# Two-layer recurrence: shorter start-up (bias split, initial state and loads moved between engines) and the last layer-1 input projection issued in two pieces

A Trainium2 kernel in raw Bass, reviewed for correctness before it was run.

## The reference

~~~python
import numpy as np
import jax
import jax.numpy as jnp
def _softmax(x, axis=-1):
    return jax.nn.softmax(x, axis=axis)
def _gelu(x):
    return jax.nn.gelu(x, approximate=True)
def _silu(x):
    return jax.nn.silu(x)
def _sigmoid(x):
    return jax.nn.sigmoid(x)
def _layernorm(x, axis=-1, eps=1e-05):
    m = jnp.mean(x, axis=axis, keepdims=True)
    v = jnp.var(x, axis=axis, keepdims=True)
    return (x - m) / jnp.sqrt(v + eps)
def _scatter_add(tgt, idx, src, axis=0):
    return tgt.at[idx].add(src)
def _segment_sum(src, seg, n):
    return jax.ops.segment_sum(src, seg, n)
kernel_name = 'mk_cond_resid_d2_seqx_r8_c2f0b0'
def setup_inputs(seed: int=0):
    np.random.seed(seed)
    _w = jnp.asarray
    def _rec_inputs():
        import jax
        import jax.numpy as jnp
        _rk = jax.random.key(seed)
        x = -0.000125 + 0.9999 * jax.random.normal(jax.random.fold_in(_rk, 1), (32, 128, 128), jnp.float32)
        _lenS = 128 - jax.random.randint(jax.random.fold_in(_rk, 7), (32,), 0, max(1, 128 // 4) + 1, jnp.int32)
        _lenS2 = 128 - jax.random.randint(jax.random.fold_in(_rk, 8), (32,), 0, max(1, 128 // 4) + 1, jnp.int32)
        cond_1024 = -0.00493535 + 1.00056 * jax.random.normal(jax.random.fold_in(_rk, 11), (32, 128), jnp.float32)
        return (x, cond_1024)
    x, cond_1024 = _rec_inputs()
    def _L0_cond_setup():
        import jax, jax.numpy as jnp
        import numpy as np
        import math
        N, T, D, H = (64, 64, 128, 128)
        key = jax.random.key(seed)
        k1, k2, k3, k4 = jax.random.split(key, 4)
        x = jax.random.normal(k1, (N, T, D), dtype=jnp.float32)
        h0 = jax.random.normal(k2, (N, H), dtype=jnp.float32)
        Wx = jax.random.normal(k3, (D, 4 * H), dtype=jnp.float32) / math.sqrt(D)
        Wh = jax.random.normal(k4, (H, 4 * H), dtype=jnp.float32) / math.sqrt(H)
        b = jnp.zeros((4 * H,), dtype=jnp.float32)
        return {'x': x, 'h0': h0, 'Wx': Wx, 'Wh': Wh, 'b': b}
    _L0_cond_all = _L0_cond_setup()
    _L0_cond_in = {k: v for k, v in _L0_cond_all.items() if k in ('Wx', 'Wh', 'b')}
    del _L0_cond_all
    def _L1_cond_setup():
        import jax, jax.numpy as jnp
        from jax import lax
        import numpy as np
        B, T, U = (64, 64, 128)
        key = jax.random.key(seed)
        k1, k2, k3 = jax.random.split(key, 3)
        x = jax.random.normal(k1, (B, T, U), dtype=jnp.float32)
        h0 = jax.random.normal(k2, (B, U), dtype=jnp.float32)
        limit = float(np.sqrt(6.0 / (2 * U + 2 * U)))
        weight = jax.random.uniform(k3, (2 * U, 2 * U), minval=-limit, maxval=limit, dtype=jnp.float32)
        bias = jnp.zeros((2 * U,), dtype=jnp.float32)
        return {'x': x, 'h0': h0, 'weight': weight, 'bias': bias}
    _L1_cond_all = _L1_cond_setup()
    _L1_cond_in = {k: v for k, v in _L1_cond_all.items() if k in ('weight', 'bias')}
    del _L1_cond_all
    return {'x': x, 'cond_1024': cond_1024, 'L0_cond_Wx': _L0_cond_in['Wx'], 'L0_cond_Wh': _L0_cond_in['Wh'], 'L0_cond_b': _L0_cond_in['b'], 'L1_cond_weight': _L1_cond_in['weight'], 'L1_cond_bias': _L1_cond_in['bias']}
def reference(x, cond_1024, L0_cond_Wx, L0_cond_Wh, L0_cond_b, L1_cond_weight, L1_cond_bias):
    import jax
    import jax.numpy as jnp
    def _L0_cond_ref(x, h0, Wx, Wh, b):
        import jax, jax.numpy as jnp
        import numpy as np
        import math
        N, T, D, H = (64, 64, 128, 128)
        Hdim = h0.shape[1]
        xW = jnp.einsum('ntd,dg->ntg', x, Wx) + b
        def step(carry, xw_t):
            prev_h, prev_c = carry
            a = xw_t + prev_h @ Wh
            i = jax.nn.sigmoid(a[:, :Hdim])
            f = jax.nn.sigmoid(a[:, Hdim:2 * Hdim])
            o = jax.nn.sigmoid(a[:, 2 * Hdim:3 * Hdim])
            g = jnp.tanh(a[:, 3 * Hdim:])
            next_c = f * prev_c + i * g
            next_h = o * jnp.tanh(next_c)
            return ((next_h, next_c), next_h)
        c0 = jnp.zeros_like(h0)
        _, hs = jax.lax.scan(step, (h0, c0), jnp.swapaxes(xW, 0, 1))
        return jnp.swapaxes(hs, 0, 1)
    def _L1_cond_ref(x, h0, weight, bias):
        import jax, jax.numpy as jnp
        from jax import lax
        import numpy as np
        B, T, U = (64, 64, 128)
        units = h0.shape[-1]
        def step(h, xt):
            cell_inputs = jnp.concatenate([xt, h], axis=-1)
            m = cell_inputs @ weight + bias
            g_act = m[:, :units]
            c_act = m[:, units:]
            c = jnp.tanh(c_act)
            g = jax.nn.sigmoid(g_act + 1.0)
            h_new = g * h + (1.0 - g) * c
            return (h_new, h_new)
        xs = jnp.swapaxes(x, 0, 1)
        _, ys = lax.scan(step, h0, xs)
        return jnp.swapaxes(ys, 0, 1)
    x = x + _L0_cond_ref(x, cond_1024, L0_cond_Wx, L0_cond_Wh, L0_cond_b)
    x = x + _L1_cond_ref(x, cond_1024, L1_cond_weight, L1_cond_bias)
    return x
_drawn_inputs = setup_inputs
def setup_inputs(seed=0):
    import zlib
    import numpy as np
    out = dict(_drawn_inputs(seed))
    spreads = {'L0_cond_b': (0.0, 0.1), 'L1_cond_bias': (0.0, 0.1)}
    factors = {}
    for name, (base, spread) in spreads.items():
        noise = np.random.default_rng([zlib.crc32(name.encode()), seed]).standard_normal(out[name].shape)
        drawn = base * np.exp(spread * noise) if base else spread * noise
        out[name] = jnp.asarray(drawn.astype(out[name].dtype))
    for name, factor in factors.items():
        out[name] = (out[name] * factor).astype(out[name].dtype)
    return out
~~~

## The kernel before

This version passed the check below.

~~~python
import concourse.bass as bass
from concourse import mybir
from contextlib import ExitStack
F32 = mybir.dt.float32
BF16 = mybir.dt.bfloat16
ALU = mybir.AluOpType
ACT = mybir.ActivationFunctionType
P = 128
N = 32
T = 128
GS = 4
GROUPS = T // GS
RING = 2 * GS
BODY = 2 * RING
QUADRANT = 32
SPLIT_STAGES = 4
ONE_ROW = 3 * QUADRANT
LAG = GS
GATE_I, GATE_F, GATE_O, GATE_G = range(4)
NG = 4
IFG = (GATE_I, GATE_F, GATE_G)
SIGMOIDS = 3
def two_layer_recurrence(nc, x, h_first, wx, wh, b0, w1, b1, out):
    x_g = x.rearrange("n (g t) d -> g t n d", t=GS)
    out_g = out.rearrange("n (g t) d -> g t n d", t=GS)
    ctx = ExitStack()
    with ctx:
        def sb(name, shape, dt=F32):
            return ctx.enter_context(nc.sbuf_tensor(name, shape, dt))
        def bank(name):
            return ctx.enter_context(nc.psum_tensor(name, [P, 512], F32))
        def sem(name):
            return ctx.enter_context(nc.semaphore(name))
        x_rows = sb("x_rows", [P, 2, P])
        cond_rows = sb("cond_rows", [N, P])
        wx_raw = sb("wx_raw", [P, NG * P])
        wh_raw = sb("wh_raw", [P, NG * P])
        w1_raw = sb("w1_raw", [P, 2, 2 * P])
        bias_rows = sb("bias_rows", [P, P])
        wx_s = sb("wx_s", [P, NG, P])
        w1x_s = sb("w1x_s", [P, 2, P])
        wh_rest = sb("wh_rest", [P, NG * P])
        wh_part = sb("wh_part", [P, 3, NG * P], BF16)
        w1h_rest = sb("w1h_rest", [P, 2 * P])
        w1h_part = sb("w1h_part", [P, 3, 2 * P], BF16)
        bias_rest = sb("bias_rest", [P, P])
        bias_lhs = sb("bias_lhs", [P, P], BF16)
        pick_sum = sb("pick_sum", [P, NG + 2])
        pick = sb("pick", [P, NG + 2], BF16)
        ident = sb("ident", [P, P])
        xT = sb("xT", [P, 2, GS, N])
        x1T = sb("x1T", [P, 2, GS, N])
        hT = sb("hT", [P, RING, N])
        h_rest = sb("h_rest", [P, 2, N])
        h_low = sb("h_low", [P, 2, N], BF16)
        sumT = sb("sumT", [P, GS, N])
        acts = sb("acts", [P, 2, (NG + 1) * N])
        acts_blank = sb("acts_blank", [P, 1])
        pair = sb("pair", [P, 2 * N])
        tanh_c = sb("tanh_c", [P, 2, N])
        acts1 = sb("acts1", [P, RING, 4, N])
        pair1 = sb("pair1", [P, 2, N])
        u_rest = sb("u_rest", [P, 2, N])
        u_low = sb("u_low", [P, 2, N], BF16)
        out_rows = sb("out_rows", [P, 2, P])
        a0 = [bank(f"a0_{i}") for i in range(2)]
        ao = [bank(f"ao_{i}") for i in range(2)]
        a1 = [bank(f"a1_{i}") for i in range(2)]
        turned_ps = bank("turned_ps")
        xT_ps, out_ps = turned_ps[:, 0:P], turned_ps[:, P:2 * P]
        cell_ps = bank("cell_ps")
        x_in = [sem(f"x_in{i}") for i in range(2)]
        cond_in = sem("cond_in")
        wx_in, wh_in, w1_in, b_in = sem("wx_in"), sem("wh_in"), sem("w1_in"), sem("b_in")
        out_stored = [sem(f"out_stored{i}") for i in range(2)]
        ident_zero, ident_ready = sem("ident_zero"), sem("ident_ready")
        rows_zero = sem("rows_zero")
        wx_ready = sem("wx_ready")
        weights_split = sem("weights_split")
        pick_step, pick_ready = sem("pick_step"), sem("pick_ready")
        bias_step, bias_ready = sem("bias_step"), sem("bias_ready")
        cond_turned = sem("cond_turned")
        ifg_summed, o_summed = sem("ifg_summed"), sem("o_summed")
        ifg_ready, o_ready = sem("ifg_ready"), sem("o_ready")
        pair_ready, cell_ready, tanh_c_ready = sem("pair_ready"), sem("cell_ready"), sem("tanh_c_ready")
        h_ready = sem("h_ready")
        a1_summed, acts1_ready = sem("a1_summed"), sem("acts1_ready")
        h_rest_ready, h_low_ready = sem("h_rest_ready"), sem("h_low_ready")
        pair1_ready = sem("pair1_ready")
        u_ready, u_rest_ready, u_low_ready = sem("u_ready"), sem("u_rest_ready"), sem("u_low_ready")
        blank_ready = sem("blank_ready")
        x_turned, xT_ready, x1_ready = sem("x_turned"), sem("xT_ready"), sem("x1_ready")
        sum_ready, out_turned, out_ready = sem("sum_ready"), sem("out_turned"), sem("out_ready")
        block = ctx.enter_context(nc.Block())
        def load_biases(eng, b, row):
            eng.wait_ge(rows_zero, 1)
            for q in range(3):
                r = QUADRANT * q + row
                eng.dma_start(bias_rows[r:r + b.shape[0] // P, :],
                              b.rearrange("(g n) -> g n", n=P)).then_inc(b_in, 16)
        def upper(ap):
            return ap.bitcast(BF16).rearrange("p (n two) -> p n two", two=2)[:, :, 1]
        def u_of(j):
            return acts1[:, (j + 1) % RING, 2, :]
        def a0_group(c):
            return a0[c][:, 0:GS * 3 * N].rearrange("p (t g n) -> p t g n", t=GS, g=3)
        def ao_group(c):
            return ao[c][:, 0:GS * N].rearrange("p (t n) -> p t n", t=GS)
        def a0_step(j):
            o = (j % GS) * 3 * N
            return a0[j // GS % 2][:, o:o + 3 * N]
        def ao_step(j):
            o = (j % GS) * N
            return ao[j // GS % 2][:, o:o + N]
        def a1_step(j):
            o = (j % GS) * 2 * N
            return a1[j // GS % 2][:, o:o + 2 * N]
        def place(j):
            return j // GS, j // GS % 2, j % GS
        def schedule(eng, body):
            body(0, True, False)
            with eng.Fori(BODY, T - BODY, BODY) as s0:
                body(s0, False, False)
            body(T - BODY, False, True)
        @block.gpsimd
        def _(pool):
            nc.gpsimd.memset(bias_rows[:, :], 0.0).then_inc(rows_zero, 1)
            nc.gpsimd.memset(ident[:, :], 0.0).then_inc(ident_zero, 1)
            pool.wait_ge(ident_zero, 1)
            nc.gpsimd.affine_select(out=ident[:, :], in_=ident[:, :], compare_op=ALU.not_equal, fill=1.0,
                                    base=0, pattern=[[-1, P]], channel_multiplier=1).then_inc(ident_ready, 1)
            nc.gpsimd.memset(bias_lhs[:, :], 1.0).then_inc(bias_step, 1)
            pool.wait_ge(b_in, 16 * 6)
            pool.wait_ge(bias_step, 1)
            nc.gpsimd.tensor_copy(bias_lhs[0:3 * QUADRANT, :],
                                  bias_rows[0:3 * QUADRANT, :]).then_inc(bias_step, 1)
            pool.wait_ge(bias_step, 2)
            nc.gpsimd.tensor_tensor(bias_rest[0:2 * QUADRANT, :], bias_rows[0:2 * QUADRANT, :],
                                    bias_lhs[0:2 * QUADRANT, :], ALU.subtract).then_inc(bias_step, 1)
            pool.wait_ge(bias_step, 3)
            nc.gpsimd.tensor_copy(bias_lhs[0:2 * QUADRANT, :],
                                  bias_rest[0:2 * QUADRANT, :]).then_inc(bias_step, 1)
            pool.wait_ge(bias_step, 4)
            nc.gpsimd.tensor_tensor(bias_rest[0:QUADRANT, :], bias_rest[0:QUADRANT, :],
                                    bias_lhs[0:QUADRANT, :], ALU.subtract).then_inc(bias_step, 1)
            pool.wait_ge(bias_step, 5)
            nc.gpsimd.tensor_copy(bias_lhs[0:QUADRANT, :], bias_rest[0:QUADRANT, :]).then_inc(bias_ready, 1)
        @block.sync
        def _(sp):
            def load_x(g, slot):
                sp.dma_start(x_rows[:, slot, :], x_g[g]).then_inc(x_in[slot], 16)
            def store_out(g, slot):
                sp.dma_start(out_g[g], out_rows[:, slot, :]).then_inc(out_stored[slot], 16)
            load_x(0, 0)
            sp.dma_start(wx_raw[:, :], wx).then_inc(wx_in, 16)
            load_biases(sp, b0, 0)
            load_x(1, 1)
            sp.dma_start(w1_raw[:, :, :], w1.rearrange("(h k) n -> k h n", h=2)).then_inc(w1_in, 16)
            sp.wait_ge(x_turned, GS)
            load_x(2, 0)
            def group(g, slot, load, store):
                if load:
                    sp.wait_ge(x_turned, (g + 2) * GS)
                    load_x(g + 3, 1 - slot)
                if store:
                    sp.wait_ge(out_ready, (g - 1) * GS)
                    store_out(g - 2, slot)
            for slot in range(2):
                group(slot, slot, True, False)
            with sp.Fori(1, GROUPS // 2 - 2) as pair:
                for slot in range(2):
                    group(pair * 2 + slot, slot, True, True)
            for g in range(GROUPS - 4, GROUPS):
                group(g, g % 2, g + 3 < GROUPS, True)
            for g in range(GROUPS, GROUPS + 2):
                sp.wait_ge(out_ready, GS * (g - 1))
                store_out(g - 2, g % 2)
            for c in range(2):
                sp.wait_ge(out_stored[c], 16 * GROUPS // 2)
        @block.tensor
        def _(pe):
            def turn_x(slot):
                nc.tensor.transpose(xT_ps, x_rows[:, slot, :], ident[:, :]).then_inc(x_turned, GS)
            def bias0(c, start=True):
                nc.tensor.matmul(a0_group(c), bias_lhs[:, :],
                                 pick[:, 1:NG].unsqueeze(1).unsqueeze(3).to_broadcast([P, GS, 3, N]),
                                 start=start, stop=False, skip_group_check=True)
                nc.tensor.matmul(ao_group(c), bias_lhs[:, :],
                                 pick[:, 0:1].unsqueeze(1).to_broadcast([P, GS, N]),
                                 start=start, stop=False, skip_group_check=True)
            def project0(c, q, start=False):
                nc.tensor.matmul(ao_group(c) if q == GATE_O else a0_group(c)[:, :, IFG.index(q), :],
                                 wx_s[:, q, :], xT[:, c, :, :], start=start, stop=False, skip_group_check=True)
            def bias1(c):
                nc.tensor.matmul(a1[c][:, 0:GS * 2 * N].rearrange("p (t g n) -> p t g n", t=GS, g=2),
                                 bias_lhs[:, :],
                                 pick[:, NG:NG + 2].unsqueeze(1).unsqueeze(3).to_broadcast([P, GS, 2, N]),
                                 start=True, stop=False, skip_group_check=True)
            def project1(c, q):
                nc.tensor.matmul(a1[c][:, 0:GS * 2 * N].rearrange("p (t g n) -> p t g n", t=GS, g=2)[:, :, q, :],
                                 w1x_s[:, q, :], x1T[:, c, :, :], start=False, stop=False,
                                 skip_group_check=True)
            PRODUCTS = ((0, 1, 2), (0, 1), (0,))
            def layer0(s, j):
                prev = (j - 1) % RING
                moving = (upper(hT[:, prev, :]), upper(h_rest[:, prev % 2, :]), h_low[:, prev % 2, :])
                def products(part, gates, weights=None):
                    for q in gates:
                        o = IFG.index(q) * N if q != GATE_O else 0
                        to = ao_step(j) if q == GATE_O else a0_step(j)[:, o:o + N]
                        for w in weights or PRODUCTS[part]:
                            mm = nc.tensor.matmul(to, wh_part[:, w, q * P:(q + 1) * P], moving[part],
                                                  start=False, stop=(part == 2), skip_group_check=True)
                    return mm
                pe.wait_ge(h_ready, s + 1)
                products(0, IFG)
                pe.wait_ge(h_rest_ready, s + 1)
                products(1, IFG)
                products(0, (GATE_O,), weights=(0, 1))
                pe.wait_ge(h_low_ready, s + 1)
                products(2, IFG).then_inc(ifg_summed, 1)
                products(0, (GATE_O,), weights=(2,))
                products(1, (GATE_O,))
                products(2, (GATE_O,)).then_inc(o_summed, 1)
            def layer1(part, r, j):
                prev = (j - 1) % RING
                moving = (upper(u_of(prev)), upper(u_rest[:, prev % 2, :]), u_low[:, prev % 2, :])[part]
                pe.wait_ge((u_ready, u_rest_ready, u_low_ready)[part], r + 1)
                for q in range(2):
                    for w in PRODUCTS[part]:
                        mm = nc.tensor.matmul(a1_step(j)[:, q * N:(q + 1) * N],
                                              w1h_part[:, w, q * P:(q + 1) * P], moving,
                                              start=False, stop=(part == 2), skip_group_check=True)
                if part == 2:
                    mm.then_inc(a1_summed, 1)
            pe.wait_ge(ident_ready, 1)
            pe.wait_ge(cond_in, 16)
            nc.tensor.transpose(cell_ps[:, 0:N], cond_rows[:, :], ident[0:N, 0:N]).then_inc(cond_turned, 1)
            pe.wait_ge(x_in[0], 16)
            turn_x(0)
            pe.wait_ge(wx_ready, 1)
            pe.wait_ge(xT_ready, GS)
            for q in range(NG):
                project0(0, q, start=q in (GATE_I, GATE_O))
            pe.wait_ge(bias_ready, 1)
            pe.wait_ge(pick_ready, 1)
            bias0(0, start=False)
            pe.wait_ge(weights_split, SPLIT_STAGES)
            def body(s0, first, last):
                for j in range(BODY):
                    s, (m, c, k) = s0 + j, place(j)
                    other = (c + 1) % 2
                    more = not (last and m == BODY // GS - 1)
                    two = not (first and m == 0)
                    r, l = s - LAG, (j - LAG) % RING
                    layer0(s, j)
                    if k == 0 and two:
                        if first and m == 1:
                            pe.wait_ge(weights_split, 2 * SPLIT_STAGES)
                        pe.wait_ge(x1_ready, s)
                        project1(other, 0)
                        project1(other, 1)
                    if k == 1:
                        bias1(c)
                        if more:
                            pe.wait_ge(x_in[other], 2 * s0 + 16 * ((m + 1) // 2 + 1))
                            turn_x(other)
                    if k == 2 and more:
                        pe.wait_ge(xT_ready, s - 2 + 2 * GS)
                        project0(other, GATE_I)
                    if k == 3 and more:
                        project0(other, GATE_G)
                    if two:
                        layer1(0, r, l)
                    if k == 1 and more:
                        bias0(other)
                    if k == 2 and more:
                        project0(other, GATE_F)
                    if k == 3 and more:
                        project0(other, GATE_O)
                    if two:
                        layer1(1, r, l)
                        layer1(2, r, l)
                    if k == 2 and not (first and m < 2):
                        pe.wait_ge(sum_ready, s - 2 - GS)
                        nc.tensor.transpose(out_ps, sumT[:, :, :].rearrange("p t n -> p (t n)"),
                                            ident[:, :]).then_inc(out_turned, GS)
            schedule(pe, body)
            pe.wait_ge(x1_ready, T)
            project1(1, 0)
            project1(1, 1)
            for k in range(GS):
                for part in range(3):
                    layer1(part, T - LAG + k, GS + k)
            for g in range(GROUPS, GROUPS + 2):
                pe.wait_ge(sum_ready, GS * (g - 1))
                if g > GROUPS:
                    pe.wait_ge(out_ready, GS * (g - 2))
                nc.tensor.transpose(out_ps, sumT[:, :, :].rearrange("p t n -> p (t n)"),
                                    ident[:, :]).then_inc(out_turned, GS)
        @block.scalar
        def _(act):
            def copy_xT(c, count):
                act.wait_ge(x_turned, count)
                nc.scalar.activation(xT[:, c, :, :].rearrange("p t n -> p (t n)"), xT_ps,
                                     ACT.Copy).then_inc(xT_ready, GS)
            def copy_out(c, count, stored):
                act.wait_ge(out_turned, count)
                if stored is not None:
                    act.wait_ge(out_stored[c], stored)
                nc.scalar.activation(out_rows[:, c, :], out_ps, ACT.Copy).then_inc(out_ready, GS)
            def layer0(s, j):
                act.wait_ge(ifg_summed, s + 1)
                nc.scalar.activation(acts[:, j % 2, N:NG * N], a0_step(j),
                                     ACT.Tanh).then_inc(ifg_ready, 1)
                act.wait_ge(o_summed, s + 1)
                nc.scalar.activation(acts[:, j % 2, 0:N], ao_step(j), ACT.Tanh).then_inc(o_ready, 1)
                act.wait_ge(cell_ready, 2 * s + 1)
                nc.scalar.activation(tanh_c[:, j % 2, :], cell_ps[:, (j % 2) * N:(j % 2 + 1) * N], ACT.Tanh,
                                     scale=0.5).then_inc(tanh_c_ready, 1)
            def layer1(r, j):
                b = j % RING
                act.wait_ge(a1_summed, r + 1)
                nc.scalar.activation(acts1[:, b, 0:4:3, :], a1_step(j).rearrange("p (g n) -> p g n", g=2),
                                     ACT.Tanh)
                nc.scalar.activation(acts1[:, b, 1, :], a1_step(j)[:, 0:N], ACT.Tanh,
                                     scale=-1.0).then_inc(acts1_ready, 1)
            act.dma_start(wh_raw[:, :], wh).then_inc(wh_in, 16)
            act.dma_start(cond_rows[:, :], h_first).then_inc(cond_in, 16)
            load_biases(act, b1, NG)
            act.wait_ge(blank_ready, 1)
            nc.scalar.activation(acts_blank[:, :], acts_blank[:, :], ACT.Tanh)
            copy_xT(0, GS)
            act.wait_ge(wx_in, 16)
            nc.scalar.activation(wx_s[:, 0:SIGMOIDS, :].rearrange("p g n -> p (g n)"), wx_raw[:, 0:SIGMOIDS * P],
                                 ACT.Copy, scale=0.5)
            nc.scalar.activation(wx_s[:, GATE_G, :], wx_raw[:, GATE_G * P:NG * P], ACT.Copy).then_inc(wx_ready, 1)
            def body(s0, first, last):
                for j in range(BODY):
                    s, (m, c, k) = s0 + j, place(j)
                    layer0(s, j)
                    if not (first and m == 0):
                        layer1(s - LAG, (j - LAG) % RING)
                    if k == 1 and not (last and m == BODY // GS - 1):
                        copy_xT((c + 1) % 2, s - 1 + 2 * GS)
                    if k == 3 and not (first and m < 2):
                        before = 2 * s0 + 16 * (m // 2 - 1)
                        copy_out(c, s - 3 - GS, None if first else before)
            schedule(act, body)
            for k in range(GS):
                layer1(T - LAG + k, GS + k)
            for g in range(GROUPS, GROUPS + 2):
                copy_out(g % 2, GS * (g - 1), 16 * (g // 2 - 1))
        @block.vector
        def _(dve):
            steps = [0]
            def then(ins):
                steps[0] += 1
                ins.then_inc(pick_step, 1)
                dve.wait_ge(pick_step, steps[0])
            def layer0_products(s, j):
                b = j % 2
                dve.wait_ge(ifg_ready, s + 1)
                nc.vector.scalar_tensor_tensor(out=pair[:, :], in0=acts[:, b, N:3 * N], scalar=1.0,
                                               in1=acts[:, b, 3 * N:5 * N], op0=ALU.add,
                                               op1=ALU.mult).then_inc(pair_ready, 1)
            def layer0_cell(s, j):
                dve.wait_ge(pair_ready, s + 1)
                for cell in (cell_ps[:, j % 2 * N:(j % 2 + 1) * N], acts[:, (j + 1) % 2, NG * N:(NG + 1) * N]):
                    nc.vector.scalar_tensor_tensor(out=cell, in0=pair[:, N:2 * N], scalar=0.5,
                                                   in1=pair[:, 0:N], op0=ALU.mult,
                                                   op1=ALU.add).then_inc(cell_ready, 1)
            def layer0_state(s, j):
                dve.wait_ge(tanh_c_ready, s + 1)
                nc.vector.scalar_tensor_tensor(out=hT[:, j % RING, :], in0=acts[:, j % 2, 0:N], scalar=1.0,
                                               in1=tanh_c[:, j % 2, :], op0=ALU.add,
                                               op1=ALU.mult).then_inc(h_ready, 1)
            def split_h(s, j):
                dve.wait_ge(h_ready, s + 2)
                nc.vector.tensor_tensor(h_rest[:, j % 2, :], hT[:, j % RING, :], upper(hT[:, j % RING, :]),
                                        ALU.subtract).then_inc(h_rest_ready, 1)
                dve.wait_ge(h_rest_ready, s + 2)
                nc.vector.tensor_tensor(h_low[:, j % 2, :], h_rest[:, j % 2, :], upper(h_rest[:, j % 2, :]),
                                        ALU.subtract).then_inc(h_low_ready, 1)
            def layer1(r, j):
                b = j % RING
                dve.wait_ge(acts1_ready, r + 1)
                nc.vector.scalar_tensor_tensor(out=pair1[:, :, :], in0=acts1[:, b, 0:2, :], scalar=1.0,
                                               in1=acts1[:, b, 2:4, :], op0=ALU.add,
                                               op1=ALU.mult).then_inc(pair1_ready, 1)
                dve.wait_ge(pair1_ready, r + 1)
                nc.vector.scalar_tensor_tensor(out=u_of(j), in0=pair1[:, 0, :], scalar=0.5,
                                               in1=pair1[:, 1, :], op0=ALU.mult,
                                               op1=ALU.add).then_inc(u_ready, 1)
                split_u_high(r, j)
            def split_u_high(r, j):
                dve.wait_ge(u_ready, r + 2)
                nc.vector.tensor_tensor(u_rest[:, j % 2, :], u_of(j), upper(u_of(j)),
                                        ALU.subtract).then_inc(u_rest_ready, 1)
            def split_u_low(r, j):
                dve.wait_ge(u_rest_ready, r + 2)
                nc.vector.tensor_tensor(u_low[:, j % 2, :], u_rest[:, j % 2, :], upper(u_rest[:, j % 2, :]),
                                        ALU.subtract).then_inc(u_low_ready, 1)
            def add_layer0(c, t0, t1):
                return nc.vector.scalar_tensor_tensor(
                    out=x1T[:, c, t0:t1, :].rearrange("p t n -> p (t n)"),
                    in0=hT[:, c * GS + t0:c * GS + t1, :].rearrange("p t n -> p (t n)"), scalar=0.5,
                    in1=xT[:, c, t0:t1, :].rearrange("p t n -> p (t n)"), op0=ALU.mult, op1=ALU.add)
            def add_layer1(c, count):
                dve.wait_ge(u_ready, count + 1)
                runs = [(0, GS)] if c == 0 else [(0, GS - 1), (GS - 1, GS)]
                for t0, t1 in runs:
                    j = c * GS + t0 + 1
                    ins = nc.vector.scalar_tensor_tensor(
                        out=sumT[:, t0:t1, :], in0=acts1[:, j % RING:j % RING + t1 - t0, 2, :], scalar=0.5,
                        in1=x1T[:, c, t0:t1, :], op0=ALU.mult, op1=ALU.add)
                ins.then_inc(sum_ready, GS)
            def split_weights(stage, parts, rest, raw, runs, done):
                dve.wait_ge(weights_split, done) if done else None
                if stage == 0:
                    for a, b, factor in runs:
                        ins = nc.vector.tensor_scalar(parts[:, 0, a:b], raw[:, a:b], factor, None, ALU.mult)
                elif stage == 1:
                    for a, b, factor in runs:
                        ins = nc.vector.scalar_tensor_tensor(out=rest[:, a:b], in0=raw[:, a:b], scalar=factor,
                                                             in1=parts[:, 0, a:b], op0=ALU.mult,
                                                             op1=ALU.subtract)
                elif stage == 2:
                    ins = nc.vector.tensor_copy(parts[:, 1, :], rest[:, :])
                else:
                    ins = nc.vector.tensor_tensor(parts[:, 2, :], rest[:, :], parts[:, 1, :], ALU.subtract)
                ins.then_inc(weights_split, 1)
            nc.vector.memset(acts_blank[:, :], 0.0).then_inc(blank_ready, 1)
            nc.vector.memset(acts[:, 0, NG * N:(NG + 1) * N], 0.0)
            dve.wait_ge(ident_ready, 1)
            then(nc.vector.tensor_tensor(pick_sum[:, :], ident[:, 0:NG + 2], ident[:, QUADRANT:QUADRANT + NG + 2],
                                         ALU.add))
            then(nc.vector.tensor_tensor(pick_sum[:, :], pick_sum[:, :],
                                         ident[:, 2 * QUADRANT:2 * QUADRANT + NG + 2], ALU.add))
            then(nc.vector.tensor_tensor(pick_sum[:, NG:NG + 1], pick_sum[:, NG:NG + 1],
                                         ident[:, ONE_ROW:ONE_ROW + 1], ALU.add))
            nc.vector.tensor_scalar(pick[:, 0:1], pick_sum[:, GATE_O:GATE_O + 1], 0.5, None, ALU.mult)
            nc.vector.tensor_scalar(pick[:, 1:3], pick_sum[:, GATE_I:GATE_F + 1], 0.5, None, ALU.mult)
            nc.vector.tensor_copy(pick[:, 3:4], pick_sum[:, GATE_G:GATE_G + 1])
            nc.vector.tensor_scalar(pick[:, 4:5], pick_sum[:, 4:5], 0.5, None, ALU.mult)
            nc.vector.tensor_copy(pick[:, 5:6], pick_sum[:, 5:6]).then_inc(pick_ready, 1)
            dve.wait_ge(cond_turned, 1)
            nc.vector.tensor_scalar(hT[:, RING - 1, :], cell_ps[:, 0:N], 2.0, None, ALU.mult).then_inc(h_ready, 1)
            nc.vector.tensor_scalar(u_of(RING - 1), cell_ps[:, 0:N], 2.0, None, ALU.mult).then_inc(u_ready, 1)
            split_h(-1, RING - 1)
            split_u_high(-1, RING - 1)
            split_u_low(-1, RING - 1)
            dve.wait_ge(wh_in, 16)
            for stage in range(SPLIT_STAGES):
                split_weights(stage, wh_part, wh_rest, wh_raw,
                              ((0, SIGMOIDS * P, 0.25), (SIGMOIDS * P, NG * P, 0.5)), stage)
            def layer1_weights(stage):
                if stage == 0:
                    dve.wait_ge(w1_in, 16)
                    nc.vector.tensor_scalar(w1x_s[:, 0, :], w1_raw[:, 0, 0:P], 0.5, None, ALU.mult)
                    nc.vector.tensor_copy(w1x_s[:, 1, :], w1_raw[:, 0, P:2 * P])
                split_weights(stage, w1h_part, w1h_rest, w1_raw[:, 1, :], ((0, P, 0.25), (P, 2 * P, 0.5)),
                              SPLIT_STAGES + stage)
            def until_cell(s, j, first):
                layer0_products(s, j)
                if not (first and j <= GS):
                    split_u_low(s - LAG - 1, (j - LAG - 1) % RING)
                layer0_cell(s, j)
            def from_cell(s, j, first):
                m, c, k = place(j)
                if k == 0 and not (first and m < 2):
                    add_layer1(c, s - GS)
                if k == 3:
                    dve.wait_ge(xT_ready, s + 1)
                    dve.wait_ge(h_ready, s + 1)
                    add_layer0(c, 0, GS - 1)
                layer0_state(s, j)
                split_h(s, j)
                if k == 3:
                    add_layer0(c, GS - 1, GS).then_inc(x1_ready, GS)
                if first and m == 0:
                    layer1_weights(k)
                else:
                    layer1(s - LAG, (j - LAG) % RING)
            cut = BODY - 2
            for j in range(cut + 1):
                until_cell(j, j, True)
                if j < cut:
                    from_cell(j, j, True)
            with dve.Fori(BODY, T - BODY, BODY) as s0:
                from_cell(s0 - 2, cut, False)
                until_cell(s0 - 1, BODY - 1, False)
                from_cell(s0 - 1, BODY - 1, False)
                for j in range(cut + 1):
                    until_cell(s0 + j, j, False)
                    if j < cut:
                        from_cell(s0 + j, j, False)
            from_cell(T - BODY - 2, cut, False)
            until_cell(T - BODY - 1, BODY - 1, False)
            from_cell(T - BODY - 1, BODY - 1, False)
            for j in range(BODY):
                until_cell(T - BODY + j, j, False)
                from_cell(T - BODY + j, j, False)
            for k in range(GS):
                split_u_low(T - LAG + k - 1, GS + k - 1)
                if k == 0:
                    add_layer1(0, T - GS)
                layer1(T - LAG + k, GS + k)
            dve.wait_ge(out_turned, T - GS)
            add_layer1(1, T)
_INS = ["x", "cond_1024", "L0_cond_Wx", "L0_cond_Wh", "L0_cond_b", "L1_cond_weight", "L1_cond_bias"]
def kernel(**inputs):
    import numpy as _np
    import concourse.bacc as _bacc
    from concourse import mybir as _mybir
    from concourse.bass_utils import run_bass_kernel_spmd as _run
    nc = _bacc.Bacc("TRN2", target_bir_lowering=False, num_devices=1)
    arrays, args = {}, []
    for name in _INS:
        a = _np.ascontiguousarray(inputs[name])
        arrays[f"in_{name}_dram"] = a
        args.append(nc.dram_tensor(f"in_{name}_dram", a.shape, _mybir.dt.from_np(a.dtype), kind="ExternalInput").ap())
    shape = inputs["x"].shape
    out = nc.dram_tensor("out_0_dram", shape, F32, kind="ExternalOutput").ap()
    two_layer_recurrence(nc, *args, out)
    r = _run(nc, [arrays], core_ids=[0])
    return r.results[0]["out_0_dram"]
~~~

## The change

The change shortens both ends of the kernel. At the start, biases are loaded once into six rows and split into three bf16 parts on the Vector engine. The Scalar engine writes the initial state, GpSimd splits it, and the first `x` transpose no longer waits for the conditioning rows. At the end, the layer-1 projection of the last group is issued for its first three steps as soon as those inputs exist, and the fourth step's projection is slotted in behind the first tail step.

~~~diff
--- before.py
+++ after.py
@@ -35,16 +35,16 @@
         cond_rows = sb("cond_rows", [N, P])
         wx_raw = sb("wx_raw", [P, NG * P])
         wh_raw = sb("wh_raw", [P, NG * P])
         w1_raw = sb("w1_raw", [P, 2, 2 * P])
-        bias_rows = sb("bias_rows", [P, P])
+        bias_rows = sb("bias_rows", [NG + 2, P])
         wx_s = sb("wx_s", [P, NG, P])
         w1x_s = sb("w1x_s", [P, 2, P])
         wh_rest = sb("wh_rest", [P, NG * P])
         wh_part = sb("wh_part", [P, 3, NG * P], BF16)
         w1h_rest = sb("w1h_rest", [P, 2 * P])
         w1h_part = sb("w1h_part", [P, 3, 2 * P], BF16)
-        bias_rest = sb("bias_rest", [P, P])
+        bias_rest = sb("bias_rest", [NG + 2, P])
         bias_lhs = sb("bias_lhs", [P, P], BF16)
         pick_sum = sb("pick_sum", [P, NG + 2])
         pick = sb("pick", [P, NG + 2], BF16)
         ident = sb("ident", [P, P])
@@ -73,13 +73,12 @@
         cond_in = sem("cond_in")
         wx_in, wh_in, w1_in, b_in = sem("wx_in"), sem("wh_in"), sem("w1_in"), sem("b_in")
         out_stored = [sem(f"out_stored{i}") for i in range(2)]
         ident_zero, ident_ready = sem("ident_zero"), sem("ident_ready")
-        rows_zero = sem("rows_zero")
         wx_ready = sem("wx_ready")
         weights_split = sem("weights_split")
         pick_step, pick_ready = sem("pick_step"), sem("pick_ready")
-        bias_step, bias_ready = sem("bias_step"), sem("bias_ready")
+        bias_ready = sem("bias_ready")
         cond_turned = sem("cond_turned")
         ifg_summed, o_summed = sem("ifg_summed"), sem("o_summed")
         ifg_ready, o_ready = sem("ifg_ready"), sem("o_ready")
         pair_ready, cell_ready, tanh_c_ready = sem("pair_ready"), sem("cell_ready"), sem("tanh_c_ready")
@@ -89,16 +88,11 @@
         pair1_ready = sem("pair1_ready")
         u_ready, u_rest_ready, u_low_ready = sem("u_ready"), sem("u_rest_ready"), sem("u_low_ready")
         blank_ready = sem("blank_ready")
         x_turned, xT_ready, x1_ready = sem("x_turned"), sem("xT_ready"), sem("x1_ready")
+        x1_early = sem("x1_early")
         sum_ready, out_turned, out_ready = sem("sum_ready"), sem("out_turned"), sem("out_ready")
         block = ctx.enter_context(nc.Block())
-        def load_biases(eng, b, row):
-            eng.wait_ge(rows_zero, 1)
-            for q in range(3):
-                r = QUADRANT * q + row
-                eng.dma_start(bias_rows[r:r + b.shape[0] // P, :],
-                              b.rearrange("(g n) -> g n", n=P)).then_inc(b_in, 16)
         def upper(ap):
             return ap.bitcast(BF16).rearrange("p (n two) -> p n two", two=2)[:, :, 1]
         def u_of(j):
             return acts1[:, (j + 1) % RING, 2, :]
@@ -123,38 +117,36 @@
                 body(s0, False, False)
             body(T - BODY, False, True)
         @block.gpsimd
         def _(pool):
-            nc.gpsimd.memset(bias_rows[:, :], 0.0).then_inc(rows_zero, 1)
             nc.gpsimd.memset(ident[:, :], 0.0).then_inc(ident_zero, 1)
             pool.wait_ge(ident_zero, 1)
             nc.gpsimd.affine_select(out=ident[:, :], in_=ident[:, :], compare_op=ALU.not_equal, fill=1.0,
                                     base=0, pattern=[[-1, P]], channel_multiplier=1).then_inc(ident_ready, 1)
-            nc.gpsimd.memset(bias_lhs[:, :], 1.0).then_inc(bias_step, 1)
-            pool.wait_ge(b_in, 16 * 6)
-            pool.wait_ge(bias_step, 1)
-            nc.gpsimd.tensor_copy(bias_lhs[0:3 * QUADRANT, :],
-                                  bias_rows[0:3 * QUADRANT, :]).then_inc(bias_step, 1)
-            pool.wait_ge(bias_step, 2)
-            nc.gpsimd.tensor_tensor(bias_rest[0:2 * QUADRANT, :], bias_rows[0:2 * QUADRANT, :],
-                                    bias_lhs[0:2 * QUADRANT, :], ALU.subtract).then_inc(bias_step, 1)
-            pool.wait_ge(bias_step, 3)
-            nc.gpsimd.tensor_copy(bias_lhs[0:2 * QUADRANT, :],
-                                  bias_rest[0:2 * QUADRANT, :]).then_inc(bias_step, 1)
-            pool.wait_ge(bias_step, 4)
-            nc.gpsimd.tensor_tensor(bias_rest[0:QUADRANT, :], bias_rest[0:QUADRANT, :],
-                                    bias_lhs[0:QUADRANT, :], ALU.subtract).then_inc(bias_step, 1)
-            pool.wait_ge(bias_step, 5)
-            nc.gpsimd.tensor_copy(bias_lhs[0:QUADRANT, :], bias_rest[0:QUADRANT, :]).then_inc(bias_ready, 1)
+            last = RING - 1
+            pool.wait_ge(h_ready, 1)
+            nc.gpsimd.tensor_tensor(h_rest[:, last % 2, :], hT[:, last, :], upper(hT[:, last, :]),
+                                    ALU.subtract).then_inc(h_rest_ready, 1)
+            pool.wait_ge(h_rest_ready, 1)
+            nc.gpsimd.tensor_tensor(h_low[:, last % 2, :], h_rest[:, last % 2, :], upper(h_rest[:, last % 2, :]),
+                                    ALU.subtract).then_inc(h_low_ready, 1)
+            pool.wait_ge(u_ready, 1)
+            nc.gpsimd.tensor_tensor(u_rest[:, last % 2, :], u_of(last), upper(u_of(last)),
+                                    ALU.subtract).then_inc(u_rest_ready, 1)
+            pool.wait_ge(u_rest_ready, 1)
+            nc.gpsimd.tensor_tensor(u_low[:, last % 2, :], u_rest[:, last % 2, :], upper(u_rest[:, last % 2, :]),
+                                    ALU.subtract).then_inc(u_low_ready, 1)
         @block.sync
         def _(sp):
             def load_x(g, slot):
                 sp.dma_start(x_rows[:, slot, :], x_g[g]).then_inc(x_in[slot], 16)
             def store_out(g, slot):
                 sp.dma_start(out_g[g], out_rows[:, slot, :]).then_inc(out_stored[slot], 16)
             load_x(0, 0)
             sp.dma_start(wx_raw[:, :], wx).then_inc(wx_in, 16)
-            load_biases(sp, b0, 0)
+            sp.dma_start(bias_rows[0:NG, :], b0.rearrange("(g n) -> g n", n=P)).then_inc(b_in, 16)
+            sp.dma_start(bias_rows[NG:NG + 2, :], b1.rearrange("(g n) -> g n", n=P)).then_inc(b_in, 16)
+            sp.dma_start(cond_rows[:, :], h_first).then_inc(cond_in, 16)
             load_x(1, 1)
             sp.dma_start(w1_raw[:, :, :], w1.rearrange("(h k) n -> k h n", h=2)).then_inc(w1_in, 16)
             sp.wait_ge(x_turned, GS)
             load_x(2, 0)
@@ -195,11 +187,11 @@
                 nc.tensor.matmul(a1[c][:, 0:GS * 2 * N].rearrange("p (t g n) -> p t g n", t=GS, g=2),
                                  bias_lhs[:, :],
                                  pick[:, NG:NG + 2].unsqueeze(1).unsqueeze(3).to_broadcast([P, GS, 2, N]),
                                  start=True, stop=False, skip_group_check=True)
-            def project1(c, q):
-                nc.tensor.matmul(a1[c][:, 0:GS * 2 * N].rearrange("p (t g n) -> p t g n", t=GS, g=2)[:, :, q, :],
-                                 w1x_s[:, q, :], x1T[:, c, :, :], start=False, stop=False,
+            def project1(c, q, t0=0, t1=GS):
+                nc.tensor.matmul(a1[c][:, 0:GS * 2 * N].rearrange("p (t g n) -> p t g n", t=GS, g=2)[:, t0:t1, q, :],
+                                 w1x_s[:, q, :], x1T[:, c, t0:t1, :], start=False, stop=False,
                                  skip_group_check=True)
             PRODUCTS = ((0, 1, 2), (0, 1), (0,))
             def layer0(s, j):
                 prev = (j - 1) % RING
@@ -233,12 +225,12 @@
                                               start=False, stop=(part == 2), skip_group_check=True)
                 if part == 2:
                     mm.then_inc(a1_summed, 1)
             pe.wait_ge(ident_ready, 1)
+            pe.wait_ge(x_in[0], 16)
+            turn_x(0)
             pe.wait_ge(cond_in, 16)
             nc.tensor.transpose(cell_ps[:, 0:N], cond_rows[:, :], ident[0:N, 0:N]).then_inc(cond_turned, 1)
-            pe.wait_ge(x_in[0], 16)
-            turn_x(0)
             pe.wait_ge(wx_ready, 1)
             pe.wait_ge(xT_ready, GS)
             for q in range(NG):
                 project0(0, q, start=q in (GATE_I, GATE_O))
@@ -280,19 +272,24 @@
                         project0(other, GATE_O)
                     if two:
                         layer1(1, r, l)
                         layer1(2, r, l)
+                    if k == 3 and not more:
+                        pe.wait_ge(x1_early, 1)
+                        project1(1, 0, 0, GS - 1)
+                        project1(1, 1, 0, GS - 1)
                     if k == 2 and not (first and m < 2):
                         pe.wait_ge(sum_ready, s - 2 - GS)
                         nc.tensor.transpose(out_ps, sumT[:, :, :].rearrange("p t n -> p (t n)"),
                                             ident[:, :]).then_inc(out_turned, GS)
             schedule(pe, body)
-            pe.wait_ge(x1_ready, T)
-            project1(1, 0)
-            project1(1, 1)
             for k in range(GS):
                 for part in range(3):
                     layer1(part, T - LAG + k, GS + k)
+                if k == 0:
+                    pe.wait_ge(x1_ready, T)
+                    project1(1, 0, GS - 1, GS)
+                    project1(1, 1, GS - 1, GS)
             for g in range(GROUPS, GROUPS + 2):
                 pe.wait_ge(sum_ready, GS * (g - 1))
                 if g > GROUPS:
                     pe.wait_ge(out_ready, GS * (g - 2))
@@ -325,17 +322,18 @@
                                      ACT.Tanh)
                 nc.scalar.activation(acts1[:, b, 1, :], a1_step(j)[:, 0:N], ACT.Tanh,
                                      scale=-1.0).then_inc(acts1_ready, 1)
             act.dma_start(wh_raw[:, :], wh).then_inc(wh_in, 16)
-            act.dma_start(cond_rows[:, :], h_first).then_inc(cond_in, 16)
-            load_biases(act, b1, NG)
             act.wait_ge(blank_ready, 1)
             nc.scalar.activation(acts_blank[:, :], acts_blank[:, :], ACT.Tanh)
             copy_xT(0, GS)
             act.wait_ge(wx_in, 16)
             nc.scalar.activation(wx_s[:, 0:SIGMOIDS, :].rearrange("p g n -> p (g n)"), wx_raw[:, 0:SIGMOIDS * P],
                                  ACT.Copy, scale=0.5)
             nc.scalar.activation(wx_s[:, GATE_G, :], wx_raw[:, GATE_G * P:NG * P], ACT.Copy).then_inc(wx_ready, 1)
+            act.wait_ge(cond_turned, 1)
+            nc.scalar.activation(hT[:, RING - 1, :], cell_ps[:, 0:N], ACT.Copy, scale=2.0).then_inc(h_ready, 1)
+            nc.scalar.activation(u_of(RING - 1), cell_ps[:, 0:N], ACT.Copy, scale=2.0).then_inc(u_ready, 1)
             def body(s0, first, last):
                 for j in range(BODY):
                     s, (m, c, k) = s0 + j, place(j)
                     layer0(s, j)
@@ -431,8 +429,10 @@
                     ins = nc.vector.tensor_tensor(parts[:, 2, :], rest[:, :], parts[:, 1, :], ALU.subtract)
                 ins.then_inc(weights_split, 1)
             nc.vector.memset(acts_blank[:, :], 0.0).then_inc(blank_ready, 1)
             nc.vector.memset(acts[:, 0, NG * N:(NG + 1) * N], 0.0)
+            then(nc.vector.memset(bias_lhs[:, :], 0.0))
+            nc.vector.memset(bias_lhs[ONE_ROW:P, :], 1.0)
             dve.wait_ge(ident_ready, 1)
             then(nc.vector.tensor_tensor(pick_sum[:, :], ident[:, 0:NG + 2], ident[:, QUADRANT:QUADRANT + NG + 2],
                                          ALU.add))
             then(nc.vector.tensor_tensor(pick_sum[:, :], pick_sum[:, :],
@@ -443,14 +443,14 @@
             nc.vector.tensor_scalar(pick[:, 1:3], pick_sum[:, GATE_I:GATE_F + 1], 0.5, None, ALU.mult)
             nc.vector.tensor_copy(pick[:, 3:4], pick_sum[:, GATE_G:GATE_G + 1])
             nc.vector.tensor_scalar(pick[:, 4:5], pick_sum[:, 4:5], 0.5, None, ALU.mult)
             nc.vector.tensor_copy(pick[:, 5:6], pick_sum[:, 5:6]).then_inc(pick_ready, 1)
-            dve.wait_ge(cond_turned, 1)
-            nc.vector.tensor_scalar(hT[:, RING - 1, :], cell_ps[:, 0:N], 2.0, None, ALU.mult).then_inc(h_ready, 1)
-            nc.vector.tensor_scalar(u_of(RING - 1), cell_ps[:, 0:N], 2.0, None, ALU.mult).then_inc(u_ready, 1)
-            split_h(-1, RING - 1)
-            split_u_high(-1, RING - 1)
-            split_u_low(-1, RING - 1)
+            dve.wait_ge(b_in, 16 * 2)
+            then(nc.vector.tensor_tensor(bias_rest[:, :], bias_rows[:, :], upper(bias_rows[:, :]), ALU.subtract))
+            nc.vector.tensor_tensor(bias_lhs[0:NG + 2, :], bias_rest[:, :], upper(bias_rest[:, :]), ALU.subtract)
+            nc.vector.tensor_copy(bias_lhs[QUADRANT:QUADRANT + NG + 2, :], upper(bias_rest[:, :]))
+            nc.vector.tensor_copy(bias_lhs[2 * QUADRANT:2 * QUADRANT + NG + 2, :],
+                                  upper(bias_rows[:, :])).then_inc(bias_ready, 1)
             dve.wait_ge(wh_in, 16)
             for stage in range(SPLIT_STAGES):
                 split_weights(stage, wh_part, wh_rest, wh_raw,
                               ((0, SIGMOIDS * P, 0.25), (SIGMOIDS * P, NG * P, 0.5)), stage)
@@ -465,16 +465,18 @@
                 layer0_products(s, j)
                 if not (first and j <= GS):
                     split_u_low(s - LAG - 1, (j - LAG - 1) % RING)
                 layer0_cell(s, j)
-            def from_cell(s, j, first):
+            def from_cell(s, j, first, final=False):
                 m, c, k = place(j)
                 if k == 0 and not (first and m < 2):
                     add_layer1(c, s - GS)
                 if k == 3:
                     dve.wait_ge(xT_ready, s + 1)
                     dve.wait_ge(h_ready, s + 1)
-                    add_layer0(c, 0, GS - 1)
+                    early = add_layer0(c, 0, GS - 1)
+                    if final:
+                        early.then_inc(x1_early, 1)
                 layer0_state(s, j)
                 split_h(s, j)
                 if k == 3:
                     add_layer0(c, GS - 1, GS).then_inc(x1_ready, GS)
@@ -499,9 +501,9 @@
             until_cell(T - BODY - 1, BODY - 1, False)
             from_cell(T - BODY - 1, BODY - 1, False)
             for j in range(BODY):
                 until_cell(T - BODY + j, j, False)
-                from_cell(T - BODY + j, j, False)
+                from_cell(T - BODY + j, j, False, final=(j == BODY - 1))
             for k in range(GS):
                 split_u_low(T - LAG + k - 1, GS + k - 1)
                 if k == 0:
                     add_layer1(0, T - GS)
~~~

## The check

The check is the build for the chip, then a run in the instruction-level simulator with its race detector on. The run must end, and the outputs must be finite and agree with the reference within bounds. The ways it can end:

A. it passes
B. a data race: two accesses to the same memory (SBUF, PSUM or DRAM) that nothing orders, a PSUM bank conflict among them
C. a semaphore race: a wait that different increments can meet, or an increment or clear that is not ordered with a wait and can change what the wait sees
D. deadlock or hang: instructions wait on each other for ever, whether the build finds the cycle, the simulator stops, or the run times out
E. NaN or inf turns up in an output or on the way
F. wrong values: finite, but they differ from the reference by more than the check allows
G. a read of memory that was never written or still holds another tile's data, or an access out of bounds
H. the build refuses the kernel: no space, an operand or instruction that the hardware rules do not allow, or a check of the builder such as low-precision accumulation
I. the chip stops the program with an error

## The review, before the run

**Bias path.** `bias_lhs` is zeroed under `then(...)`. Rows 96–127 are set to 1.0, and rows 0–5, 32–37 and 64–69 get the low, middle and high parts. `pick` selects exactly those rows plus row 96, and with the zeroing every row is initialised. Start partitions are legal, and both inputs of each `tensor_tensor` start at partition 0. `b_in` receives 2 × 16 and the wait is `16 * 2`. Only the last copy increments `bias_ready`; the `pick` writes already rely on the same in-order pattern. Three truncations of 8 bits recover the fp32 bias.

**Initial state.** The Scalar engine reads `cell_ps` after `cond_turned`. The Vector engine's first write to `cell_ps` comes after `ifg_ready`, which that engine raises later in its own order. `u_of(7)` is `acts1[:, 0, 2, :]`, which ACT's layer-1 writes (indices 0, 3 and 1) leave alone.

**Semaphores now incremented by two engines.**
- `h_ready`: ACT gives 1. DVE gives 2 only after `tanh_c_ready` 1, which follows on ACT.
- `h_rest_ready`, `h_low_ready`: Pool gives 1. PE waits for both before `ifg_summed`, and DVE's increment follows from that.
- `u_ready`, `u_rest_ready`, `u_low_ready`: PE waits for all three before `a1_summed` 1, and DVE's increment follows `acts1_ready` 1.
- DVE's first `split_u_low` is for r = 0 at j = 5, so step −1 is not split twice.

Pool's reads of `hT[:, 7]`, `h_rest[:, 1]` and `u_rest[:, 1]` end before DVE overwrites them, through the same chains.

**Deadlock.** PE waits for `x1_early` after `layer1(2, ...)` at j = 15. DVE raises it after `until_cell(127)`, which needs only PE's `layer0(127)`. `x1_ready` reaches 4 × 32 = 128 = T. No cycle found.

**Early projection.** `project1(1, q, 0, GS - 1)` writes bank `a1[1]` while ACT reads step 123 from `a1[0]`. `bias1(1)` ran at j = 13. This is safe.

**Late projection: least trusted.** The tail now runs `layer1` for k = 0 on `a1_step(4)`, which is columns 0–63 of `a1[1]`. Its last matmul raises `a1_summed` to 125. PE then executes `pe.wait_ge(x1_ready, T)` and `project1(1, 0, GS - 1, GS)`, then the same for gate 1. These write columns 192–255 of the same bank.

ACT is released by that same `a1_summed` and runs two Tanh activations that read `a1_step(4)` from `a1[1]`.

The `x1_ready` wait does not order the two. DVE raises it to 128 inside `from_cell(127)`, before its `layer1(123)`. PE's k = 0 step already waited for `u_ready` 125, which comes after that. The wait is therefore satisfied on arrival, and PE goes straight into the bank ACT is reading. No wait on `acts1_ready`, or on `u_ready` 126, stands before `project1`.

The Trainium skill's PSUM page says that two engines in one bank and quadrant collide even at disjoint columns, reads included.

Other places keep this rule. The next `layer1` write waits for `u_ready`, which follows ACT's read. `bias1(c)` sits at k = 1 for that reason. `a0` and `ao` have separate banks. In `turned_ps`, `xT_ready` orders ACT's read of `xT_ps` before PE's write of `out_ps`, and the `h_ready` chain orders ACT's read of `out_ps` before the next `turn_x`. The old tail did both whole projections before any tail `layer1`. The new tail is the only unordered pair found in one bank.

A wait for `u_ready` 126 before these two matmuls, or placing them after `layer1(0, ...)` of k = 1, would close it. Columns do not overlap, so values would be right if only bytes were compared.

**Numerics.** Each layer-1 projection lands once per step, on top of bias with `start=False`. Values are unchanged.

A 13%, B 78%, C 3%, D 1%, E 0.5%, F 1%, G 1%, H 2%, I 0.5%

Forecast: B

## The result

The version failed with a data race.

~~~text
PsumBankConflict: PSUM bank conflict (core 0): Activation READ(a1_1) and the earlier PE WRITE(a1_1) both use PSUM bank 5, partitions 0-31, and nothing orders them: the earlier instruction is PE instruction #4925 and engine Activation is only synchronized with PE instructions through #4923. Two engines may not access one 2048-byte PSUM bank within the same 32-partition quadrant at the same time, reads included and whether or not their bytes overlap (here partitions 0-127 on PE and 0-127 on Activation): the bank is one single-ported RAM per partition and the hardware does not arbitrate. On trn2 the NEFF runs to completion and NRT reports TRAINIUM_NC_ERROR_TYPE_PSUM_COLLISION (NRT_EXEC_COMPLETED_WITH_ERR, code 1004), a colliding read can return corrupted data and a colliding Activation or DVE write is mostly dropped; measured for every pairing of a PE write, an Activation read or write and a DVE read or write in one block, clean across quadrants and across banks. Order the two with a semaphore wait, or put them on different banks. (neuron-cc's scheduler fences such pairs, in a pass concourse does not run; Tile serializes the accesses to each PSUM bank.)
Prior Instruction I-2363 :  PE Matmult out=[dt.float32@a1_1_set+224:[[512, 128], [1, 32]]] in=[dt.float32@x1T_set+224:[[256, 128], [1, 32]], dt.float32@w1x_s_set+128:[[256, 128], [1, 128]]] start_tensor_calc=False stop_tensor_calc=False tile_size=(128, 128) tile_position=(0, 0) 
Current Instruction I-3013 : ACT Activation wait:S[a1_summed]>=125 out=[dt.float32@acts1_set+512:[[1024, 128], [96, 2], [1, 32]]] in=[dt.float32@a1_1_set:[[512, 128], [1, 64]], 0, 1, 0] func=ActivationFunctionType.Tanh 
~~~

## The repair

A later version passed the same check. Against the failing version:

~~~diff
--- before.py
+++ after.py
@@ -282,13 +282,12 @@
                         nc.tensor.transpose(out_ps, sumT[:, :, :].rearrange("p t n -> p (t n)"),
                                             ident[:, :]).then_inc(out_turned, GS)
             schedule(pe, body)
+            pe.wait_ge(x1_ready, T)
+            project1(1, 0, GS - 1, GS)
+            project1(1, 1, GS - 1, GS)
             for k in range(GS):
                 for part in range(3):
                     layer1(part, T - LAG + k, GS + k)
-                if k == 0:
-                    pe.wait_ge(x1_ready, T)
-                    project1(1, 0, GS - 1, GS)
-                    project1(1, 1, GS - 1, GS)
             for g in range(GROUPS, GROUPS + 2):
                 pe.wait_ge(sum_ready, GS * (g - 1))
                 if g > GROUPS:
~~~

## Which parts matter

Each of these was run through the same check:

- only the part of the repair at lines 285 to 285 (from `for k in range(GS):`) of the failing version: failed with a data race, as before
- only the part of the repair at lines 288 to 291 (from `if k == 0:`) of the failing version: passed the check

## Why

The fault is in the new tail of the tensor block:

`if k == 0:`
`pe.wait_ge(x1_ready, T)`
`project1(1, 0, GS - 1, GS)`
`project1(1, 1, GS - 1, GS)`

These lines follow the three `layer1` parts of the first tail step. For k = 0 those parts work on step 124 through `a1_step(4)`, which is columns 0–63 of `a1[1]`. In part 2, `mm.then_inc(a1_summed, 1)` raises `a1_summed` to 125.

On the Scalar engine, `layer1(T - LAG + k, GS + k)` with k = 0 waits for exactly that value. It then runs two Tanh activations, both reading `a1_step(4)`.

PE does not pause for ACT after the increment. Its next two matmuls write the fourth step's columns of the same bank. The offset is 3 × 64 = 192, so gate 0 takes 192–223 and gate 1 takes 224–255.

The message matches this. The PE write is `a1_1_set+224` with 32 columns, the gate 1 piece. The Activation waits for `S[a1_summed]>=125` and reads 64 columns from the start of `a1_1_set`. Its output offset is 512 = 4 × 128, slot 4 of `acts1`. The Activation is synchronized with PE through #4923 and the write is #4925, which fits the incrementing matmul followed by gate 0 and gate 1.

The wait on `x1_ready` cannot order the pair. DVE raises it to 128 in `from_cell` for step 127, before the `layer1` of step 123 in the same call. PE had already waited for `u_ready` 125, which that later call produces. The wait also concerns DVE's data, and says nothing about ACT's read.

The columns do not overlap, but the checked rule is per bank and quadrant.

The part runs separate the two halves of the repair. Adding the projections before the loop while keeping the late ones still fails with the race. Deleting the late ones alone passes, so the deletion at lines 288 to 291 is what removes the report.

By the code, though, the deletion alone is not a cure. The early piece covers only `t0 = 0` to `GS - 1`, and nothing else projects the fourth step of the last group. Step 127 of layer 1 would then lack its input projection. That this passed shows that the check's bounds did not catch the loss of that term at one step of 128. The size of the error is not shown.

The insertion before the loop restores the term in a safe place. `bias1(1)` has already started the accumulation in the bank, and from then on ACT does not read it until `a1_summed` 125. PE's order puts that increment after both projections. Later PE writes to the bank, for step 125, wait for `u_ready` 126. DVE raises that only after `acts1_ready` 125, hence after both of ACT's reads. The full repair is therefore a real cure: the deletion removes the race and the insertion keeps the result whole. The early piece under `x1_early` is unchanged and passes.

Keeping the late placement with a wait for `u_ready` 126 before the two matmuls should also order the pair (not run).

The evidence does not settle why the gate 1 write is named rather than gate 0, nor what the repair costs in time.

## On a chip

It can do harm on trn2. The Trainium skill's PSUM page reports that a TensorE write overlapping a ScalarE read in one bank and quadrant raises `PSUM_COLLISION` (status 1004) even on disjoint columns, and that colliding reads mostly return wrong data, which would here corrupt step 124's gates. Whether these two short matmuls really coincide with the Tanh reads on a chip depends on timing that nothing shown measures.

## The review in hindsight

The review was right, in both letter and cause. The deciding step was to follow `a1_summed` = 125 to both of its consequences: ACT starts reading `a1_step(4)`, while PE moves on to the same bank.

It then closed the one apparent guard: "The wait is therefore satisfied on arrival, and PE goes straight into the bank ACT is reading." That rested on the order inside `from_cell`, where `x1_ready` is raised before `layer1`, and on PE's earlier wait for `u_ready` 125.

It judged by bank rather than by columns (0–63 against 192–255), and compared with the old tail, which did all projections first. The repair returns these two matmuls to that place. Its own suggested fixes were not run. No real flaw was found in the reasoning that led to the forecast.

## What to carry to other kernels

When a PSUM write is moved later in an accumulation sequence, list who may already be reading that bank, and look for a wait that follows the read. A wait for the write's own input data need not give that order: trace whether that data is produced after the read. Judge by bank and 32-partition quadrant, since disjoint columns do not help. A passing run is also no proof that every term is still computed: here deleting a projection passed the check, so count each contribution in the code as well.
